# A change to a kernel

A Trainium2 kernel in raw Bass. Each change is traced through the code before it is run; then its result is given, and at the end why.

## The kernel

This version passes the check below. Parts that the changes do not touch are left out, as marked.

~~~python
from contextlib import ExitStack
import numpy as np
import concourse.bass as bass
from concourse import mybir
from concourse.alu_op_type import AluOpType as ALU
ACT = mybir.ActivationFunctionType
F32 = mybir.dt.float32
F32R = mybir.dt.float32r
BF16 = mybir.dt.bfloat16
U32 = mybir.dt.uint32
AX = mybir.AxisListType
P = 128
NB, L, DM = 2, 512, 512
T = NB * L
TT = T // P
KD = DM // P
EPS = 1e-5
G, H, PH, NS, KC = 8, 64, 64, 128, 4
HG = H // G
CG = HG * PH
MG = CG // P
MC = MG + 2
CH = L // P
HT = NB * H + 16
NPI = MG + MC + MG
NR, EB = 16, 4
NT = 2 * T // P + NR - 1
# ... lines 28 to 34 stand in the diff
NA, RK = 64, 16
def phase_semaphores(nc, ctx, tag):
    taken = []
    def sem(name):
        taken.append(nc.alloc_semaphore(f"{tag}_{name}"))
        return taken[-1]
# ... lines 41 to 51 left out
def layernorm_phase(nc, x_dram, xT, ident, x_res, tag, s_acc=None, ahead=None, ident_dram=None, xn_dram=None, x1_dram=None):
    with ExitStack() as ctx:
        sb = lambda n, s, d=F32: ctx.enter_context(nc.sbuf_tensor(f"{tag}_{n}", s, d))
        sem = phase_semaphores(nc, ctx, tag)
# ... lines 56 to 65 left out
        half = sb("half", [P, TT])
# ... lines 67 to 152 left out
        def _(dve):
# ... lines 154 to 162 left out
            def low(i):
                dve.wait_ge(hi_done, i + 1)
                part = (slice(None), slice(None), slice(i * P, (i + 1) * P))
# ... lines 166 to 210 left out
def small_phase(nc, w_small, small_bias, a_log, w_pieces, xT, ident, wx, wg, dtT, daz_dram, din_dram, route_dram):
    with ExitStack() as ctx:
        sb = lambda n, s, d=F32: ctx.enter_context(nc.sbuf_tensor(f"sm_{n}", s, d))
        sem = phase_semaphores(nc, ctx, "sm")
        pieces = [(wx, m) for m in range(MC)] + [(wg, m) for m in range(MG)]
# ... lines 216 to 222 left out
        v, ab, e, u, lnu, d, r, mx, z, dA, first, din = (sb(n, [P, L]) for n in (
# ... lines 224 to 314 left out
        def _(dve):
# ... lines 316 to 325 left out
            for b in range(NB):
                dve.wait_ge(pe_z, b + 1)
                rows = slice(b * H, (b + 1) * H)
# ... lines 329 to 364 left out
def ssm_phase(nc, w_pieces, conv_par, d_par, n_par, xT, ident, wx, wg, dtT, daz_dram, din_dram, s_acc):
    with ExitStack() as ctx:
        sb = lambda n, s, d=F32: ctx.enter_context(nc.sbuf_tensor(f"ss_{n}", s, d))
        sem = phase_semaphores(nc, ctx, "ss")
        two = lambda n, s: [sb(f"{n}{i}", s, F32R) for i in range(2)]
# ... lines 370 to 388 left out
        S = sb("S", [P, 2, CG])
# ... lines 390 to 396 left out
        half = sb("half", [P, 1])
# ... lines 398 to 402 left out
        py = ctx.enter_context(nc.psum_tensor("ss_py", [P, 2, MG, P], F32))
# ... lines 404 to 408 left out
        proj, gatep, tr, cb, ds, yp, ssq, outp = (sem(n) for n in (
            "proj", "gatep", "tr", "cb", "ds", "yp", "ssq", "outp"))
# ... lines 411 to 418 left out
        row = lambda dram, i: dram[bass.ds(i, 1)].rearrange("a p n -> p (a n)")
        O, X, GT = 0, MG, MG + MC
# ... lines 421 to 968 left out
def moe_phase(nc, w_gu, w_dn, route_par, xn_dram, y_dram, route_dram, xT, ident, f_acc):
    with ExitStack() as ctx:
        sb = lambda n, s, d=F32: ctx.enter_context(nc.sbuf_tensor(f"mo_{n}", s, d))
        sem = phase_semaphores(nc, ctx, "mo")
# ... lines 973 to 988 left out
        tiles = sb("tiles", [P, NR])
        upto = sb("upto", [P, NR])
        before = sb("before", [P, NR])
        place = sb("place", [P, TT, NR])
        pick = sb("pick", [P, 2, TT, NR])
        at = sb("at", [P, 2, TT])
# ... lines 995 to 1015 left out
        px = ctx.enter_context(nc.psum_tensor("mo_px", [P, 2, 512], F32))
        ld_w = [sem(f"ld_w{i}") for i in range(NW)]
        ld_first, first_high, first_low = [sem("ld_first0"), sem("ld_first1")], sem("first_high"), sem("first_low")
        gp, up, sl_d, af_d, ah_d, al_d, guh, gul, dnh, dnl = (sem(n) for n in (
# ... lines 1020 to 1071 left out
        def _(pe):
# ... lines 1073 to 1094 left out
            def down(t):
                pe.wait_ge(atl_d, t + 1)
                pe.wait_ge(rdl_d, t + 1)
                if t >= 2:
                    pe.wait_ge(y_d, t - 1)
                matmul3(pe, pd[:, t % 2, :], both(aT, slice(None), t % 2), both(rdn, slice(None), t % 2), True, True).then_inc(dt_p, 1)
# ... lines 1101 to 1159 left out
        def _(act):
            def high(e):
                dst = gu[0][:, e % 2].rearrange("p k n -> p (k n)")
# ... lines 1163 to 1247 left out
        def _(dve):
            done = [0]
# ... lines 1250 to 1290 left out
            def inverse():
                every = [P, 2 * TT, 32]
                then(dve.tensor_tensor(in_tile[:], io[:, 0:32].unsqueeze(1).to_broadcast(every), tile_of[:].unsqueeze(2).to_broadcast(every), ALU.is_equal))
                for j in range(2):
                    part = in_tile[:, j * TT:(j + 1) * TT, :]
# ... lines 1296 to 1326 left out
            def shared(u):
# ... lines 1328 to 1340 left out
                part = (slice(None), e, slice(b * L, (b + 1) * L))
# ... lines 1342 to 1360 left out
            for n, (i, j) in enumerate(pairs):
                if j == 0:
                    dve.wait_ge(f_d, i + 1)
                else:
                    dve.wait_ge(f_add, n)
# ... lines 1366 to 1372 stand in the diff
        stage = sb("stage", [P, 2, KD, DM])
        w = [wq] + [[sb(f"{n}{i}", [P, KD, DM], F32R) for i in range(2)] for n in ("wk", "wv")]
        rot = sb("rot", [P, P])
        cos = sb("cos", [P, L])
        sin = sb("sin", [P, L])
        raw = sb("raw", [P, 2, L])
# ... lines 1379 to 1386 stand in the diff
        lg = sb("lg", [P, TT, NA])
        v8 = sb("v8", [P, TT, 2, 8])
# ... lines 1389 to 1394 left out
        pq = ctx.enter_context(nc.psum_tensor("qk_pq", [P, 2, 512], F32))
        pr = ctx.enter_context(nc.psum_tensor("qk_pr", [P, 2, 512], F32))
        pl = ctx.enter_context(nc.psum_tensor("qk_pl", [P, 2, 512], F32))
# ... lines 1398 to 1405 stand in the diff
        items = [(b, i, m) for b in range(NB) for i in range(2) for m in range(KD)]
        N = len(items)
        @block.sync
        def _(sp):
            for i, src in ((1, w_k), (2, w_v)):
                sp.dma_start(stage[:, i - 1].rearrange("p k n -> p (k n)"), src).then_inc(ld[i - 1], 16)
                if i == 1:
                    for dst, src in ((rot[:], rot_dram), (cos[:], cos_dram), (sin[:], sin_dram)):
# ... lines 1414 to 1432 stand in the diff
                pe.wait_ge(raw_d, n + 1)
                if n >= 2:
                    pe.wait_ge(t1_d, n - 1)
                if n == 0:
                    pe.wait_ge(ldc, 48)
                pe.matmul(pr[:, n % 2, :], rot[:], raw[:, n % 2, :], start=True, stop=True).then_inc(rotd, 1)
# ... lines 1439 to 1457 left out
            for i in range(TT):
# ... lines 1459 to 1479 left out
                last.then_inc(vp, 1)
        @block.scalar
        def _(act):
            def first_part(n):
                act.wait_ge(qr_d, n + 1)
# ... lines 1485 to 1493 stand in the diff
            high(1)
            for n in range(N):
                if n == KD:
                    high(2)
                    act.wait_ge(ld_r, 16)
                    act.activation(wr[0][:], wr_in[:], ACT.Copy).then_inc(rh_d, 1)
                act.wait_ge(proj, n + 1)
                if n >= 2:
# ... lines 1502 to 1517 stand in the diff
                    act.wait_ge(sh_d, TT)
                    act.activation(ex[:], sh[:], ACT.Exp).then_inc(ex_d, 1)
                act.wait_ge(vp, i + 1)
                act.activation(V1[:, i, :, 0:HD], pq[:, i % 2, :].rearrange("p (h d) -> p h d", d=HD), ACT.Copy).then_inc(v_d, 1)
        @block.gpsimd
        def _(pool):
# ... lines 1524 to 1527 left out
            for n in range(N):
# ... lines 1529 to 1532 left out
                if n == KD + 2:
                    pool.wait_ge(rh_d, 1)
                    pool.tensor_tensor(wr[1][:], wr_in[:], wr[0][:].bitcast(F32), ALU.subtract).then_inc(rl_d, 1)
                if n == 2 * KD:
                    pool.memset(V1[:], 1.0).then_inc(vz, 1)
                pool.wait_ge(raw_d, n + 1)
# ... lines 1539 to 1544 stand in the diff
                dve.wait_ge(rotd, n + 1)
                if n == 0:
                    dve.wait_ge(ldc, 48)
                if n >= 2:
                    dve.wait_ge(qr_d, n - 1)
                dve.tensor_tensor(t1[:, n % 2, :], pr[:, n % 2, :], sin[:], ALU.mult).then_inc(t1_d, 1)
            def total(n):
                dve.wait_ge(t1_d, n + 1)
# ... lines 1553 to 1578 stand in the diff
                ins.then_inc(chain, 1)
                dve.wait_ge(chain, links[0])
# ... lines 1581 to 1583 left out
            for i in range(TT):
                dve.wait_ge(lg_d, i + 1)
                link(dve.max(v8[:, i, 0, :], lg[:, i, :]))
                dve.tensor_scalar(sh[:, i, :], lg[:, i, :], v8[:, i, 0, 0:1], None, ALU.subtract).then_inc(sh_d, 1)
# ... lines 1588 to 1591 left out
            dve.wait_ge(ex_d, 1)
            link(dve.tensor_tensor(tk[:], tk[:], ex[:], ALU.mult))
# ... lines 1594 to 1603 stand in the diff
        second = lambda n, s, at: nc.alloc_sbuf_tensor_at(f"fi_{n}", s, F32R, offset=at)
        NU = NB * HN // HU
        UB = NU // NB
        NP = NU // 2
# ... lines 1608 to 1628 stand in the diff
        ons = [sb(f"on{i}", [P, KD, L], F32R) for i in range(2)]
        gb = sb("gb", [P, 2, L])
        hf1 = sb("hf1", [P, KT // 2, L])
        hs_low = second("hs_low0", [P, KT, L], x1_at)
        hs_low1 = [second("hs_low1", [P, KT // 2, L], s_acc_at + KT // 2 * L * 4),
# ... lines 1634 to 1647 stand in the diff
        ldp = [sem(f"ldp{i}") for i in range(RING)]
        ldg = [sem("ldg0"), sem("ldg1")]
        ldx = [sem(f"ldx{i}") for i in range(4)]
        s1, mx_d, cm_d, part_d, mt, np_d, s2, ex_d, pv, oT_d = (sem(n) for n in (
            "s1", "mx_d", "cm_d", "part_d", "mt", "np_d", "s2", "ex_d", "pv", "oT_d"))
        wh_d, wl_d, bh_d, bl_d, hp, hg_d = (sem(n) for n in (
# ... lines 1654 to 1659 left out
        packed = [sem("packed0"), sem("packed1")]
        st = [sem("st0"), sem("st1")]
# ... lines 1662 to 1681 stand in the diff
        for i in range(TH):
            fill[OUT0 + i // 2].append(("o", i))
        weigh_late = (OUT0 + 2, OUT0 + 3)
        uses = [("d", 0), ("d", 1)] + [u for v in range(NU - 2) for u in fill[v]]
# ... lines 1686 to 1690 left out
        h_low = lambda b, k: hs_low1[2 * k // KT][:, k % (KT // 2), :] if b else hs_low[:, k, :]
        hs = lambda b, k, t: (hs_high[:, KT * b + k, tile(t)], h_low(b, k)[:, tile(t)])
        s_of = lambda i: s_acc[:, i, :] if i < TH else s_last[:, i - TH, :]
        out_bank = {i: (p1[:, i % 2, :], ph[:, i % 2, :])[i // 2 % 2] for i in range(TH, TT)}
        up_bank = [px[:], p2[:, 0, :], p2[:, 1, :], po[:]]
# ... lines 1696 to 1707 stand in the diff
                        sp.wait_ge(wl_d, n - RING + 1)
                    else:
                        sp.wait_ge(bl_d, n - RING - NAO + 1)
                kind, k = pieces[n]
                src = {"a": lambda: w_ab[k], "b": lambda: w_ab[KT + k], "o": lambda: w_o[:, k * DM:(k + 1) * DM]}[kind]()
                sp.dma_start(stage[:, n % RING, :], src).then_inc(ldp[n % RING], 16)
            def ranks(i):
                a = slice(i * NA // KT, (i + 1) * NA // KT)
                sp.dma_start(g_ranks.rearrange("(a r) t -> a r t", r=RK)[a],
                             g_dram[a].unsqueeze(1).to_broadcast([NA // KT, RK, T])).then_inc(spread[i % 2], 16)
            def gates(n):
                i, b = n // NB, n % NB
                sp.wait_ge(spread[i % 2], 16 * (i // 2 + 1))
                if n >= 2:
                    sp.wait_ge(hg_d, n - 1)
# ... lines 1723 to 1732 stand in the diff
                sp.wait_ge(bounced[w % 2], 16 * (w // 2 + 1))
                heads = rows_dram[w % 2].rearrange("(c x r) t -> x c r t", x=2, r=HD)
                for x, dst in enumerate((num, den)):
                    sp.dma_start(dst[(w % 2) * HU * HD:(w % 2 + 1) * HU * HD, w // 2 % 2, :], heads[x]).then_inc(packed[w % 2], 16)
            def residual(i):
                if i == 0:
                    sp.wait_ge(pv, NU)
                if i >= 4:
                    sp.wait_ge(re_d, i - 3)
                sp.dma_start(xr[:, i % 4, :], x1_dram[tile(i), :]).then_inc(ldx[i % 4], 16)
# ... lines 1743 to 1757 stand in the diff
            for v in range(NU):
                if v + 3 < NU:
                    load(v + 3)
                if v + 3 < N:
# ... lines 1762 to 1781 left out
            for i in range(2):
# ... lines 1783 to 1829 stand in the diff
            def use_free(n):
                if n >= 2:
                    kind, i = uses[n - 2]
                    pe.wait_ge(hg_d if kind == "d" else f_d, i + 1)
            def down(n, k):
                i, b = n // NB, n % NB
# ... lines 1836 to 1842 stand in the diff
                    last.then_inc(hp, 1)
            def output(i, k):
                if i < TH:
                    at = uses.index(("o", i))
                    dst = ph[:, at % 2, :]
# ... lines 1848 to 1851 left out
                else:
                    dst = out_bank[i]
# ... lines 1854 to 1864 left out
            def up(i):
# ... lines 1866 to 1870 left out
                elif i == 3:
                    pe.wait_ge(oT_d, NU)
                else:
                    pe.wait_ge(ga_d, i - 3)
                for k in range(KT):
                    if i % TH == 0:
                        pe.wait_ge(hl_d[b], k + 1)
                    if i == 0:
# ... lines 1879 to 1906 stand in the diff
            up(0)
            for i in range(TH, TT):
# ... lines 1909 to 1914 left out
        @block.scalar
# ... lines 1916 to 1930 stand in the diff
                    act.wait_ge(packed[v % 2], 16 * 2 * (v // 2))
                act.activation(oT[:, v % 2, :], po[:], ACT.Copy).then_inc(oT_d, 1)
            def split_high(n):
                kind, k = pieces[n]
                act.wait_ge(ldp[n % RING], 16 * (n // RING + 1))
                if kind == "a" and k >= 2:
                    act.wait_ge(hp, NB * (k - 1))
                if kind == "o":
                    act.wait_ge(pv, UB)
                act.activation(target(0, n), stage[:, n % RING, :], ACT.Copy).then_inc(wh_d, 1)
# ... lines 1941 to 1945 left out
            def high_h(b, k):
                act.wait_ge(s2, BK * (NU - 2 + 2 * b))
                act.wait_ge(hg_d, NB * k + b + 1)
                act.activation(hs_high[:, KT * b + k, :], hf(NB * k + b), ACT.Copy).then_inc(hh_d[b], 1)
            def copy_output(i):
                act.wait_ge(fo, i + 1)
                if i >= TH:
                    act.wait_ge(pv, NU)
                act.activation(s_of(i), ph[:, uses.index(("o", i)) % 2, :] if i < TH else out_bank[i], ACT.Copy).then_inc(f_d, 1)
            def gate(i):
                act.wait_ge(fp, i + 1)
# ... lines 1957 to 1964 stand in the diff
                    weigh(v, s)
# ... lines 1966 to 1997 left out
        def _(pool):
            def split_low(n):
                pool.wait_ge(wh_d, n + 1)
                pool.tensor_tensor(target(1, n), stage[:, n % RING, :], target(0, n).bitcast(F32), ALU.subtract).then_inc(wl_d, 1)
# ... lines 2002 to 2010 left out
            def low_tile(t):
                pool.wait_ge(oht_d, t + 1)
                pool.tensor_tensor(ons[1][:, KD - 1, tile(t)], num[:, 1, tile(t)], ons[0][:, KD - 1, tile(t)].bitcast(F32),
                                   ALU.subtract).then_inc(olt_d, 1)
            def low_h(k):
                pool.wait_ge(hh_d[0], k + 1)
                pool.tensor_tensor(h_low(0, k), hf(NB * k), hs_high[:, k, :].bitcast(F32), ALU.subtract).then_inc(hl_d[0], 1)
            def maxima_parts(w):
# ... lines 2019 to 2025 stand in the diff
                pool.wait_ge(part_d, 4 * w + 2)
# ... lines 2027 to 2034 stand in the diff
                    maxima_parts(v + 1)
# ... lines 2036 to 2057 left out
        def _(dve):
            def reduce(w, s):
                n = BK * w + s
                dve.wait_ge(s1, n + 1)
# ... lines 2062 to 2079 stand in the diff
                dve.tensor_tensor(hf(n), ph[:, uses.index(("d", n)) % 2, :], gb[:, n % 2, :], ALU.mult).then_inc(hg_d, 1)
            def invert(p, i):
# ... lines 2082 to 2085 left out
            def split_b(k):
                dve.wait_ge(ldp[(NAO + k) % RING], 16 * ((NAO + k) // RING + 1))
# ... lines 2088 to 2097 left out
            def result(i):
# ... lines 2099 to 2102 left out
                dve.tensor_tensor(pr[:, i % 2, :], s_of(i), ga[:, i % 2, :], ALU.mult).then_inc(pr_d, 1)
                dve.wait_ge(pr_d, i + 1)
                dve.wait_ge(ldx[i % 4], 16 * (i // 4 + 1))
# ... lines 2106 to 2115 stand in the diff
                combine(w)
            weigh(0)
            for v in range(NU):
                if v < NU - 1 and v + 1 not in weigh_late:
# ... lines 2120 to 2143 left out
def build_program(nc, x, w_small, small_bias, a_log, route_par, ident_dram, w_pieces,
                  conv_par, d_par, n_par, w_gu, w_dn, w_q, w_k, w_v, w_o, rot, cos, sin, mask,
                  w_r, w_ab, out):
    scratch = lambda n, s, d=F32: nc.dram_tensor(n, s, d, kind="Internal").ap()
    daz_dram = scratch("daz_dram", (TT, H, P))
    din_dram = scratch("din_dram", (TT, H, P))
# ... lines 2150 to 2157 stand in the diff
    x1_dram = scratch("x1_dram", (T, DM))
    with ExitStack() as ctx:
        sb = lambda n, s, d=F32: ctx.enter_context(nc.sbuf_tensor(n, s, d))
        ident = sb("ident", [P, P])
        xT = [sb(f"xT{i}", [P, KD, T], F32R) for i in range(2)]
        s_acc = sb("s_acc", [P, TT, DM])
        s_acc_at = nc.sbuf_base - TT * DM * 4
        layernorm_phase(nc, x, xT, ident, None, "n0", s_acc, ident_dram=ident_dram, xn_dram=xn_dram)
        with ExitStack() as layer:
# ... lines 2167 to 2170 left out
            small_phase(nc, w_small, small_bias, a_log, w_pieces, xT, ident, wx, wg, dtT, daz_dram, din_dram, route_dram)
            ssm_phase(nc, w_pieces, conv_par, d_par, n_par, xT, ident, wx, wg, dtT, daz_dram, din_dram, s_acc)
# ... lines 2173 to 2184 stand in the diff
    I, GN = H * PH, G * NS
    def kmajor(rows):
        return rows.reshape(-1, KD, P).transpose(2, 1, 0)
# ... lines 2188 to 2192 left out
    pieces = [out_w, tiles(per_group(I, CG)), tiles(per_group(2 * I, NS)), tiles(per_group(2 * I + GN, NS)), tiles(per_group(0, CG))]
# ... lines 2194 to 2212 left out
    mask = np.where(np.arange(P)[None, :] > np.arange(P)[:, None], np.float32(-1e30), np.float32(0))
# ... lines 2214 to 2250 left out
~~~

## The check

Each version is built for the chip and then run in the instruction-level simulator with its race detector on. The run must end, and the outputs must be finite and agree with the reference within bounds. A version can fail by a data race, a semaphore race, a deadlock, NaN or inf, wrong values, a read of memory that it has not written, or a refusal by the build. The simulator fills memory that was never written with NaN and refuses most reads of bytes that still belong to an earlier tile.

## Change 1, to the kernel above

~~~diff
--- before.py
+++ after.py
@@ -28,7 +28,7 @@
 NW, NX, NY = 9, 5, 3
 HN, HD, HU = 32, 16, 4
 TH = L // P
-RUNS = (3, 2, 1)
+RUNS = (2, 1)
 KB = HD * sum(RUNS)
 KR = KB + 3
 NEG = -3.0e38
@@ -1366,7 +1366,15 @@
                 dve.wait_ge(back[n % NG], 16 * (n // NG + 1))
                 dve.scalar_tensor_tensor(f_acc[:, i, :], yg[n % NG], route_wt[:, i, j:j + 1], f_acc[:, i, :],
                                          ALU.mult, ALU.add).then_inc(f_add, 1)
-def qkv_phase(nc, wq, w_k, w_v, rot_dram, cos_dram, sin_dram, w_r, xT, ident, V1, q_stack, k_stack, g_dram):
+def load_unit(sp, QK, q_stack, k_stack, w, done):
+    UB, SB = HN // HU, QK.shape[1]
+    b, m = w // UB, w % UB
+    for x, src in enumerate((q_stack, k_stack)):
+        rows = src[b, m // 2].rearrange("a (d h) t -> (a d) h t", d=HD)
+        for o in range(2):
+            h = m % 2 * HU + o
+            sp.dma_start(QK[P // 2 * o:P // 2 * o + KB, w % SB, x].bitcast(F32), rows[:, h:h + HU - 1:2, :]).then_inc(done, 16)
+def qkv_phase(nc, wq, w_k, w_v, rot_dram, cos_dram, sin_dram, w_r, xT, ident, V1, q_stack, k_stack, g_dram, QK, w_ab, wa, mask_dram, identb, maskb):
     with ExitStack() as ctx:
         sb = lambda n, s, d=F32: ctx.enter_context(nc.sbuf_tensor(f"qk_{n}", s, d))
         sem = phase_semaphores(nc, ctx, "qk")
@@ -1379,8 +1387,7 @@
         t1 = sb("t1", [P, 2, L])
         t2 = sb("t2", [P, 2, L])
         qr = sb("qr", [P, 2, L])
-        r1 = sb("r1", [P, 2, L])
-        parts = sb("parts", [P, 2, 3, L], BF16)
+        parts = sb("parts", [P, 2, 2, L], F32R)
         wr_in = sb("wr_in", [P, KD, NA])
         wr = [sb(f"wr{i}", [P, KD, NA], F32R) for i in range(2)]
         lgT = sb("lgT", [NA, T])
@@ -1398,8 +1405,10 @@
         ld_r, chain, rh_d, rl_d, lp, lT_d, tr, lg_d, gates_d, ex_d, sh_d, gt, gT_d, g_st = (sem(n) for n in (
             "ld_r", "chain", "rh_d", "rl_d", "lp", "lT_d", "tr", "lg_d", "gates_d", "ex_d", "sh_d", "gt", "gT_d", "g_st"))
         ld = [sem(f"ld{i}") for i in range(2)]
-        ldc, proj, rotd, raw_d, t1_d, t2_d, qr_d, p1_d, r1_d, p2_d, p3_d, vp, v_d, vz = (sem(n) for n in (
-            "ldc", "proj", "rotd", "raw_d", "t1_d", "t2_d", "qr_d", "p1_d", "r1_d", "p2_d", "p3_d", "vp", "v_d", "vz"))
+        ldc, proj, rotd, raw_d, t1_d, t2_d, qr_d, p1_d, p2_d, vp, v_d, vz = (sem(n) for n in (
+            "ldc", "proj", "rotd", "raw_d", "t1_d", "t2_d", "qr_d", "p1_d", "p2_d", "vp", "v_d", "vz"))
+        ld_a, ah_d, al_d = [sem("ld_a0"), sem("ld_a1")], sem("ah_d"), sem("al_d")
+        ld_m, const_d, ld_qk = sem("ld_m"), sem("const_d"), sem("ld_qk")
         st = [sem("st0"), sem("st1")]
         wh_d, wl_d = sem("wh_d"), [sem(f"wl_d{i}") for i in range(2)]
         block = ctx.enter_context(nc.Block())
@@ -1414,19 +1423,27 @@
                         sp.dma_start(dst, src).then_inc(ldc, 16)
             sp.dma_start(wr_in[:].rearrange("p k n -> p (k n)"), w_r).then_inc(ld_r, 16)
             for n, (b, i, m) in enumerate(items):
-                sp.wait_ge(p3_d, n + 1)
                 sp.wait_ge(p1_d, n + 1)
                 sp.wait_ge(p2_d, n + 1)
                 at = 0
                 for r in RUNS:
-                    src = parts[:, n % 2, 0:r] if i == 0 else parts[:, n % 2, 3 - r:4 - r].to_broadcast([P, r, L])
+                    src = (parts[:, n % 2, 0:r] if i == 0 else parts[:, n % 2, 2 - r:3 - r].to_broadcast([P, r, L])).bitcast(F32)
                     sp.dma_start((q_stack, k_stack)[i][b, m, at:at + r].rearrange("a p t -> p a t"), src).then_inc(st[n % 2], 16)
                     at += r
+            sp.wait_ge(qr_d, N)
+            for k in range(2):
+                sp.dma_start(t1[:, k, :], w_ab[k]).then_inc(ld_a[k], 16)
+            sp.dma_start(t2[:, 0, 0:2 * P], mask_dram).then_inc(ld_m, 16)
+            sp.wait_ge(proj, N)
+            sp.wait_ge(wl_d[1], 1)
+            for i in range(2):
+                sp.wait_ge(st[i], 16 * len(RUNS) * N // 2)
+            for w in range(3):
+                load_unit(sp, QK, q_stack, k_stack, w, ld_qk)
             sp.wait_ge(gT_d, TT)
             sp.dma_start(g_dram, gT[:]).then_inc(g_st, 16)
             sp.wait_ge(g_st, 16)
-            for i in range(2):
-                sp.wait_ge(st[i], 16 * len(RUNS) * N // 2)
+            sp.wait_ge(ld_qk, 16 * 4 * 3)
         @block.tensor
         def _(pe):
             def rotate(n):
@@ -1485,9 +1502,6 @@
                 if n >= 2:
                     act.wait_ge(st[n % 2], 16 * len(RUNS) * (n // 2))
                 act.activation(parts[:, n % 2, 0, :], qr[:, n % 2, :], ACT.Copy).then_inc(p1_d, 1)
-            def second_part(n):
-                act.wait_ge(r1_d, n + 1)
-                act.activation(parts[:, n % 2, 1, :], r1[:, n % 2, :], ACT.Copy).then_inc(p2_d, 1)
             def high(i):
                 act.wait_ge(ld[i - 1], 16)
                 act.activation(w[i][0][:], stage[:, i - 1], ACT.Copy).then_inc(wh_d, 1)
@@ -1502,16 +1516,15 @@
                     act.wait_ge(rotd, n - 1)
                     act.wait_ge(t2_d, n - 1)
                 act.activation(raw[:, n % 2, :], pq[:, n % 2, :], ACT.Copy).then_inc(raw_d, 1)
-                if n >= 2:
-                    second_part(n - 2)
                 if n:
                     first_part(n - 1)
-            second_part(N - 2)
             first_part(N - 1)
-            second_part(N - 1)
             for b in range(NB):
                 act.wait_ge(lp, b + 1)
                 act.activation(lgT[:, b * L:(b + 1) * L], pl[0:NA, b, :], ACT.Copy).then_inc(lT_d, 1)
+            for k in range(2):
+                act.wait_ge(ld_a[k], 16)
+                act.activation(wa[0][:, k, :], t1[:, k, :], ACT.Copy).then_inc(ah_d, 1)
             act.wait_ge(vz, 1)
             for i in range(TT):
                 if i == TT - 3:
@@ -1539,6 +1552,9 @@
                 if n >= 2:
                     pool.wait_ge(qr_d, n - 1)
                 pool.tensor_tensor(t2[:, n % 2, :], raw[:, n % 2, :], cos[:], ALU.mult).then_inc(t2_d, 1)
+            for k in range(2):
+                pool.wait_ge(ah_d, k + 1)
+                pool.tensor_tensor(wa[1][:, k, :], t1[:, k, :], wa[0][:, k, :].bitcast(F32), ALU.subtract).then_inc(al_d, 1)
         @block.vector
         def _(dve):
             def rotary(n):
@@ -1553,26 +1569,19 @@
                 dve.wait_ge(t2_d, n + 1)
                 if n >= 2:
                     dve.wait_ge(p1_d, n - 1)
-                    dve.wait_ge(r1_d, n - 1)
+                    dve.wait_ge(p2_d, n - 1)
                 dve.tensor_tensor(qr[:, n % 2, :], t1[:, n % 2, :], t2[:, n % 2, :], ALU.add).then_inc(qr_d, 1)
-            def first_rest(n):
+            def second_part(n):
                 dve.wait_ge(p1_d, n + 1)
-                if n >= 2:
-                    dve.wait_ge(p3_d, n - 1)
-                    dve.wait_ge(p2_d, n - 1)
-                dve.tensor_tensor(r1[:, n % 2, :], qr[:, n % 2, :], parts[:, n % 2, 0, :], ALU.subtract).then_inc(r1_d, 1)
-            def third_part(n):
-                dve.wait_ge(p2_d, n + 1)
-                dve.tensor_tensor(parts[:, n % 2, 2, :], r1[:, n % 2, :], parts[:, n % 2, 1, :], ALU.subtract).then_inc(p3_d, 1)
+                dve.tensor_tensor(parts[:, n % 2, 1, :], qr[:, n % 2, :], parts[:, n % 2, 0, :].bitcast(F32), ALU.subtract).then_inc(p2_d, 1)
             for n in range(N + 1):
                 if n < N:
                     rotary(n)
                 if n:
-                    first_rest(n - 1)
+                    second_part(n - 1)
                 if n < N:
                     total(n)
-                if n:
-                    third_part(n - 1)
+            dve.tensor_copy(identb[:], ident[:]).then_inc(const_d, 1)
             links = [0]
             def link(ins):
                 links[0] += 1
@@ -1594,10 +1603,13 @@
             link(dve.tensor_reduce(sm[:], tk[:], AX.X, ALU.add))
             link(dve.reciprocal(sm[:], sm[:]))
             dve.tensor_tensor(tk[:], tk[:], sm[:].to_broadcast([P, TT, NA]), ALU.mult).then_inc(gates_d, 1)
+            dve.wait_ge(ld_m, 16)
+            for x in range(2):
+                dve.tensor_copy(maskb[:, :, x, :], t2[:, 0, 0:2 * P].rearrange("p (a c) -> p a c", c=P)).then_inc(const_d, 1)
             for i in range(TT):
                 dve.wait_ge(gt, i + 1)
                 dve.tensor_copy(gT[:, i * P:(i + 1) * P], pl[0:NA, i % 2, 0:P]).then_inc(gT_d, 1)
-def final_phase(nc, q_stack, k_stack, V1, w_o, w_ab, mask_dram, ident, xT, s_acc, x1, V1_at, s_acc_at, x1_at, x1_dram, g_dram, g_ranks, rows_dram, out):
+def final_phase(nc, q_stack, k_stack, V1, w_o, w_ab, wa, identb, maskb, QK, xT, s_acc, x1, V1_at, s_acc_at, x1_at, x1_dram, g_dram, g_ranks, rows_dram, out):
     with ExitStack() as ctx:
         sb = lambda n, s, d=F32: ctx.enter_context(nc.sbuf_tensor(f"fi_{n}", s, d))
         sem = phase_semaphores(nc, ctx, "fi")
@@ -1608,21 +1620,17 @@
         SB, BK, NS1, RING = 4, 10, 2, 3
         KT = NA * RK // P
         N = NB * KT
-        QK = sb("QK", [P, SB, 2, HU, L], BF16)
-        hs_high = second("hs_high", [P, N, L], nc.sbuf_base - N * L * 4)
-        QS = [QK[0:KR, q, 0] for q in range(SB)]
-        KS = [QK[0:KR, q, 1] for q in range(SB)]
+        QK_at = nc.sbuf_base
+        sb("QK", [P, SB, 2, HU // 2, L])
+        hs_high = second("hs_high", [P, N, L], QK_at)
+        half = lambda o, n=P // 2: slice(P // 2 * o, P // 2 * o + n)
         stage = sb("stage", [P, RING, DM])
-        wa = [sb(f"wa{i}", [P, 2, DM], F32R) for i in range(2)]
-        mask_in = sb("mask_in", [P, 2, P])
-        maskb = sb("maskb", [P, 2, P], BF16)
-        identb = sb("identb", [P, P], BF16)
-        mx = sb("mx", [P, 2, TH, HU])
-        blk = sb("blk", [P, 2, HU, TH])
-        mrest = sb("mrest", [P, TH, HU])
-        parts = sb("parts", [P, 2, TH, 3, HU], BF16)
-        nparts = sb("nparts", [3 * HU, 2, L], BF16)
-        PT = sb("PT", [P, 3, 5 * L])
+        mx = sb("mx", [P, 2, TH, 2, HU // 2])
+        blk = sb("blk", [P, 2, 2, HU // 2, TH])
+        mrest = sb("mrest", [P, TH, 2, HU // 2])
+        parts = sb("parts", [P, 2, TH, 2, 3, HU // 2], BF16)
+        nparts = sb("nparts", [3 * HU, L])
+        PT = sb("PT", [P, 15, L])
         oT = sb("oT", [P, 2, L])
         num = sb("num", [P, 2, L])
         den = sb("den", [P, 2, L])
@@ -1634,14 +1642,13 @@
                    second("hs_low2", [P, KT // 2, L], nc.sbuf_base - KT // 2 * L * 4)]
         wb = [t[:].rearrange("p k t -> p (k t)").rearrange("p (n c) -> p n c", c=L) for t in xT]
         wo = [second(f"wo{i}", [P, KD, DM], V1_at + i * KD * DM * 4) for i in range(2)]
-        spare = PT[:].rearrange("p s c -> p (s c)").rearrange("p (n c) -> p n c", c=L)
-        s_last, xr, ga, pr, res = (spare[:, i:j] for i, j in ((0, 4), (4, 8), (8, 10), (10, 12), (12, 14)))
+        s_last, xr, ga, pr, res = (PT[:, i:j] for i, j in ((0, 4), (4, 8), (8, 10), (10, 12), (12, 14)))
         p1 = ctx.enter_context(nc.psum_tensor("fi_p1", [P, 2, 512], F32))
         p2 = ctx.enter_context(nc.psum_tensor("fi_p2", [P, 2, 512], F32))
         po = ctx.enter_context(nc.psum_tensor("fi_po", [P, 512], F32))
         px = ctx.enter_context(nc.psum_tensor("fi_px", [P, 512], F32))
         ph = ctx.enter_context(nc.psum_tensor("fi_ph", [P, 2, 512], F32))
-        ldc, const_d, rows_d = sem("ldc"), sem("const_d"), sem("rows_d")
+        neg_d, rows_d = sem("neg_d"), [sem("rows_d0"), sem("rows_d1")]
         spread = [sem("spread0"), sem("spread1")]
         ldq = [sem(f"ldq{i}") for i in range(SB)]
         ldm = [sem(f"ldm{i}") for i in range(SB)]
@@ -1662,20 +1669,23 @@
         block = ctx.enter_context(nc.Block())
         tile = lambda t: slice(t * P, (t + 1) * P)
         def bank(s):
-            h = 2 * (s // 5)
-            return [[(h, 0)], [(h + 1, 0)], [(h, 1), (h, 3)], [(h + 1, 1), (h + 1, 3)], [(h, 2), (h + 1, 2)]][s % 5]
+            o, kind = s % 2, s // 2
+            if kind == 4:
+                return [(o, 2), (2 + o, 2)]
+            g = kind // 2
+            return [(2 * g + o, 3), (2 * g + o, 1)] if kind % 2 else [(2 * g + o, 0)]
         place = {}
         for s in range(BK):
             at = 0
             for h, j in bank(s):
-                place[h, j] = (s // 5, s % 5 * L + at)
+                place[h, j] = (s, at)
                 at += L - j * P
-        pieces = [("a", k) for k in range(KT - 1)] + [("o", 0), ("o", 1), ("o", 2), ("a", KT - 1), ("o", 3)]
+        pieces = [("a", k) for k in range(2, KT - 1)] + [("o", 0), ("o", 1), ("o", 2), ("a", KT - 1), ("o", 3)]
         NAO = len(pieces)
         pieces += [("b", k) for k in range(KT)]
         piece_no = {p: n for n, p in enumerate(pieces)}
-        split_in = {0: (2,), 2: (3,), 4: (4,), 6: (5,), 8: (6, 7), 9: (8, 9), 10: (10, 11)}
-        load_in = {0: (3, 4), 1: (5,), 3: (6,), 5: (7,), 7: (8,), 9: (9, 10), 10: (11, 12), 11: (13, 14), 14: (15, 16, 17), 15: (18, 19)}
+        split_in = {0: (0,), 2: (1,), 4: (2,), 6: (3,), 8: (4, 5), 9: (6, 7), 10: (8, 9)}
+        load_in = {1: (3,), 3: (4,), 5: (5,), 7: (6,), 9: (7, 8), 10: (9, 10), 11: (11, 12), 14: (13, 14, 15), 15: (16, 17)}
         target = lambda i, n: {"a": lambda k: wa[i][:, k % 2, :], "o": lambda k: wo[i][:, k, :], "b": lambda k: wb[i][:, k, :]}[pieces[n][0]](pieces[n][1])
         OUT0 = UB + 3
         fill = {v: [("d", v + 2)] for v in range(NU - 2)}
@@ -1696,12 +1706,9 @@
         @block.sync
         def _(sp):
             def load(w):
-                b, m, q = w // UB, w % UB, w % SB
                 if w >= SB:
                     sp.wait_ge(s2, BK * (w - SB + 1))
-                for dst, src in ((QS[q], q_stack), (KS[q], k_stack)):
-                    rows = src[b, m // 2].rearrange("a (d h) t -> (a d) h t", d=HD)
-                    sp.dma_start(dst[0:KB, :, :], rows[:, m % 2 * HU:(m % 2 + 1) * HU, :]).then_inc(ldq[q], 16)
+                load_unit(sp, QK, q_stack, k_stack, w, ldq[w % SB])
             def piece(n):
                 if n >= RING:
                     if n - RING < NAO:
@@ -1723,10 +1730,13 @@
                 sp.dma_start(gb[:, n % 2, :], g_ranks[i * P:(i + 1) * P, b * L:(b + 1) * L]).then_inc(ldg[n % 2], 16)
             def maxima_rows(w):
                 sp.wait_ge(np_d, w + 1)
-                for i in range(3):
-                    sp.dma_start(QS[w % SB][KB + i:KB + i + 1, :, :], nparts[i * HU:(i + 1) * HU, w % 2, :]).then_inc(ldm[w % SB], 16)
+                for o in range(2):
+                    sp.dma_start(QK[P // 2 * o + KB:P // 2 * o + KR, w % SB, 0].bitcast(F32), nparts[6 * o:6 * o + 6, :]).then_inc(ldm[w % SB], 16)
             def pack(w):
                 sp.wait_ge(oT_d, w + 1)
+                if w == 0:
+                    for o in range(2):
+                        sp.wait_ge(rows_d[o], 16 * SB)
                 if w >= 4:
                     sp.wait_ge(ol_d, w // 2 - 1)
                 sp.dma_start(rows_dram[w % 2], oT[:, w % 2, :]).then_inc(bounced[w % 2], 16)
@@ -1743,15 +1753,15 @@
             def store(i):
                 sp.wait_ge(re_d, i + 1)
                 sp.dma_start(out[tile(i), :], res[:, i % 2, :]).then_inc(st[i % 2], 16)
-            load(0)
-            sp.dma_start(mask_in[:].rearrange("p a t -> p (a t)"), mask_dram).then_inc(ldc, 16)
-            piece(0)
-            load(1)
             ranks(0)
-            piece(1)
-            piece(2)
-            load(2)
+            sp.wait_ge(neg_d, 1)
+            for o in range(2):
+                for q in range(SB):
+                    sp.dma_start(QK[P // 2 * o + KB:P // 2 * o + KR, q, 1].bitcast(F32),
+                                 num[0:3, 0:1, :].to_broadcast([3, HU // 2, L])).then_inc(rows_d[o], 16)
             ranks(1)
+            for n in range(RING):
+                piece(n)
             gates(0)
             gates(1)
             maxima_rows(0)
@@ -1783,47 +1793,59 @@
                 sp.wait_ge(st[i], 16 * TT // 2)
         @block.tensor
         def _(pe):
-            def maxima(w, s):
-                q, n = w % SB, BK * w + s
-                if s == 0:
-                    pe.wait_ge(ldq[q], 16 * 2 * (w // SB + 1))
-                if n >= 2:
-                    pe.wait_ge(mx_d, n - 1)
+            def masked(dst, which, done):
+                for d in dst:
+                    pe.matmul(d, identb[:], maskb[:, which, 0:d.shape[1], :], start=False, stop=True).then_inc(done, 1)
+            def diagonal(p, kind, first):
+                blocks = p.rearrange("p (a c) -> p a c", c=P)
+                if kind == 4:
+                    return blocks[:, 0 if first else 1:4:2, :]
+                if kind % 2:
+                    return blocks[:, 0:2, :] if first else blocks[:, 0:4:3, :]
+                return blocks[:, 0:1, :] if first else blocks[:, 3:4, :]
+            def maxima(w, slot):
+                q, n = w % SB, BK * w + 2 * slot
+                if slot == 0 and w >= 3:
+                    pe.wait_ge(ldq[q], 16 * 4 * ((w - 3) // SB + 1))
+                pe.wait_ge(mx_d, n)
                 at = 0
-                for h, j in bank(s):
-                    i, c = TH - 1 - j, L - j * P
-                    pe.matmul(p1[:, n % 2, at:at + c], QS[q][0:KB, h, tile(i)], KS[q][0:KB, h, 0:c], start=True, stop=False)
+                for e in range(len(bank(2 * slot))):
+                    for o in range(2):
+                        h, j = bank(2 * slot + o)[e]
+                        i, c = TH - 1 - j, L - j * P
+                        pe.matmul(p1[:, o, at:at + c], QK[half(o, KB), q, 0, h // 2, tile(i)], QK[half(o, KB), q, 1, h // 2, 0:c],
+                                  start=(e == 0), stop=False)
                     at += c
-                    last = pe.matmul(p1[:, n % 2, at - P:at], identb[:], maskb[:, 0, :], start=False, stop=True)
-                last.then_inc(s1, 1)
+                masked([diagonal(p1[:, o, :], slot, False) for o in range(2)], 0, s1)
             def turn_maxima(w):
                 pe.wait_ge(part_d, 4 * (w + 1))
                 pe.wait_ge(np_d, w)
                 for i in range(TH):
-                    last = pe.matmul(px[0:3 * HU, tile(i)], parts[:, w % 2, i].rearrange("p a h -> p (a h)"), identb[:],
+                    last = pe.matmul(px[0:3 * HU, tile(i)], parts[:, w % 2, i].rearrange("p o a g -> p (o a g)"), identb[:],
                                      start=True, stop=True)
                 last.then_inc(mt, 1)
-            def scores(v, s):
-                q, n = v % SB, BK * v + s
-                if s == 0:
-                    pe.wait_ge(ldm[q], 48 * (v // SB + 1))
-                if n >= 2:
-                    pe.wait_ge(ex_d, n - 1)
+            def scores(v, slot):
+                q, n = v % SB, BK * v + 2 * slot
+                if slot == 0:
+                    pe.wait_ge(ldm[q], 32 * (v // SB + 1))
+                pe.wait_ge(ex_d, n)
                 at = 0
-                for h, j in bank(s):
-                    c = L - j * P
-                    pe.matmul(p2[:, n % 2, at:at + c], KS[q][:, h, tile(j)], QS[q][:, h, j * P:L], start=True, stop=False)
-                    last = pe.matmul(p2[:, n % 2, at:at + P], identb[:], maskb[:, 1, :], start=False, stop=True)
+                for e in range(len(bank(2 * slot))):
+                    for o in range(2):
+                        h, j = bank(2 * slot + o)[e]
+                        c = L - j * P
+                        pe.matmul(p2[:, o, at:at + c], QK[half(o, KR), q, 1, h // 2, tile(j)], QK[half(o, KR), q, 0, h // 2, j * P:L],
+                                  start=(e == 0), stop=False)
                     at += c
-                last.then_inc(s2, 1)
+                masked([diagonal(p2[:, o, :], slot, True) for o in range(2)], 1, s2)
             def values(v, j):
                 if j == 0:
                     pe.wait_ge(ex_d, BK * (v + 1))
                     pe.wait_ge(oT_d, v)
                 for c in range(HU):
-                    pair, at = place[c, j]
+                    s, at = place[c, j]
                     last = pe.matmul(po[32 * c:32 * c + 32, j * P:L], V1[:, v // UB * TH + j, v % UB * HU + c, :],
-                                     PT[:, (2 * v + pair) % 3, at:at + L - j * P],
+                                     PT[:, (BK * v + s) % 15, at:at + L - j * P],
                                      start=(j == 0), stop=(j == TH - 1), skip_group_check=True)
                 if j == TH - 1:
                     last.then_inc(pv, 1)
@@ -1836,7 +1858,8 @@
                 at = uses.index(("d", n))
                 if k == 0:
                     use_free(at)
-                    pe.wait_ge(wl_d, piece_no["a", i] + 1)
+                    if i >= 2:
+                        pe.wait_ge(wl_d, piece_no["a", i] + 1)
                 last = matmul3(pe, ph[:, at % 2, :], both(wa, slice(None), i % 2, tile(k)),
                                both(xT, slice(None), k, slice(b * L, (b + 1) * L)), k == 0, k == KD - 1)
                 if k == KD - 1:
@@ -1879,28 +1902,29 @@
                         pe.wait_ge(bl_d, k + 1)
                     last = matmul3(pe, up_bank[i % 4], hs(b, k, i % TH), both(wb, slice(None), k), k == 0, k == KT - 1)
                 last.then_inc(fp, 1)
-            pe.wait_ge(const_d, 2)
             for w in range(2):
-                for s in range(BK):
+                for s in range(BK // 2):
                     maxima(w, s)
-                    if w == 1 and s == 5:
+                    if w == 1 and s == 3:
                         turn_maxima(0)
-                    if s % 2 and s < 2 * KD:
-                        down(w, s // 2)
-            pe.wait_ge(rows_d, 1)
+                    if s < KD:
+                        down(w, s)
+            for o in range(2):
+                pe.wait_ge(rows_d[o], 16 * SB)
             for v in range(NU):
                 steps = [(f, u, k) for f, u in fill.get(v, ()) for k in range(KD)]
                 if v == NU - 1:
                     steps = [("o", i, k) for k in range(2) for i in range(TH, TT)]
-                for s in range(BK):
+                for s in range(BK // 2):
                     if v + 2 < NU:
                         maxima(v + 2, s)
-                    if s == 4 and v + 1 < NU:
+                    scores(v, s)
+                    if s == 2 and v + 1 < NU:
                         turn_maxima(v + 1)
-                    scores(v, s)
-                    if 1 <= s <= TH and v:
-                        values(v - 1, s - 1)
-                    for f, u, k in steps[s * len(steps) // BK:(s + 1) * len(steps) // BK]:
+                    if v:
+                        for j in ((0,), (1, 2, 3), (), (), ())[s]:
+                            values(v - 1, j)
+                    for f, u, k in steps[2 * s * len(steps) // BK:2 * (s + 1) * len(steps) // BK]:
                         down(u, k) if f == "d" else output(u, k)
             for j in range(TH):
                 values(NU - 1, j)
@@ -1916,15 +1940,15 @@
         def _(act):
             def keep_rows(w):
                 act.wait_ge(mt, w + 1)
-                if w >= 2:
-                    act.wait_ge(ldm[(w - 2) % SB], 48 * ((w - 2) // SB + 1))
-                act.activation(nparts[:, w % 2, :], px[0:3 * HU, :], ACT.Copy).then_inc(np_d, 1)
+                if w:
+                    act.wait_ge(ldm[(w - 1) % SB], 32 * ((w - 1) // SB + 1))
+                act.activation(nparts[:], px[0:3 * HU, :], ACT.Copy).then_inc(np_d, 1)
             def weigh(v, s):
-                n, k = BK * v + s, 2 * v + s // 5
+                n = BK * v + s
                 act.wait_ge(s2, n + 1)
-                if k >= 3 and s % 5 == 0:
-                    act.wait_ge(pv, (k - 3) // 2 + 1)
-                act.activation(PT[:, k % 3, s % 5 * L:(s % 5 + 1) * L], p2[:, n % 2, :], ACT.Exp, scale=HD ** -0.5).then_inc(ex_d, 1)
+                if s % 5 == 0 and n >= 15:
+                    act.wait_ge(pv, (n - 15) // BK + 1)
+                act.activation(PT[:, n % 15, :], p2[:, n % 2, :], ACT.Exp, scale=HD ** -0.5).then_inc(ex_d, 1)
             def copy_values(v):
                 act.wait_ge(pv, v + 1)
                 if v >= 2:
@@ -1957,8 +1981,6 @@
                 if i >= 2:
                     act.wait_ge(pr_d, i - 1)
                 act.activation(ga[:, i % 2, :], up_bank[i % 4], ACT.Silu, scale=2.0).then_inc(ga_d, 1)
-            split_high(0)
-            split_high(1)
             keep_rows(0)
             for v in range(NU):
                 for s in range(BK):
@@ -2019,7 +2041,7 @@
                 pool.wait_ge(cm_d, 2 * (w + 1))
                 if w >= 2:
                     pool.wait_ge(mt, w - 1)
-                part = lambda a: parts[:, w % 2, :, a, :]
+                part = lambda a: parts[:, w % 2, :, :, a, :]
                 pool.tensor_copy(part(0), mx[:, w % 2]).then_inc(part_d, 1)
                 pool.wait_ge(part_d, 4 * w + 1)
                 pool.tensor_tensor(mrest[:], mx[:, w % 2], part(0), ALU.subtract).then_inc(part_d, 1)
@@ -2027,8 +2049,6 @@
                 pool.tensor_copy(part(1), mrest[:]).then_inc(part_d, 1)
                 pool.wait_ge(part_d, 4 * w + 3)
                 pool.tensor_tensor(part(2), mrest[:], part(1), ALU.subtract).then_inc(part_d, 1)
-            split_low(0)
-            split_low(1)
             maxima_parts(0)
             for v in range(NU):
                 if v + 1 < NU:
@@ -2062,18 +2082,18 @@
                 if s == 0 and w >= 2:
                     dve.wait_ge(part_d, 4 * (w - 1))
                 src = p1[:, n % 2, :]
-                h, j = bank(s)[0]
-                if j == 0:
-                    dst = mx[:, w % 2, TH - 1, h:h + 1]
-                elif j == 1:
-                    dst, src = blk[:, w % 2, h, :], src.rearrange("p (a c) -> p a c", c=P)
+                o, kind = s % 2, s // 2
+                if kind == 4:
+                    dst, src = mx[:, w % 2, 1, o, :], src.rearrange("p (a c) -> p a c", c=2 * P)
+                elif kind % 2:
+                    dst, src = blk[:, w % 2, o, kind // 2, :], src.rearrange("p (a c) -> p a c", c=P)
                 else:
-                    dst, src = mx[:, w % 2, 1, h:h + 2], src.rearrange("p (a c) -> p a c", c=2 * P)
+                    dst = mx[:, w % 2, TH - 1, o, kind // 2:kind // 2 + 1]
                 dve.tensor_reduce(dst, src, AX.X, ALU.max).then_inc(mx_d, 1)
             def combine(w):
                 dve.wait_ge(mx_d, BK * (w + 1))
-                dve.tensor_reduce(mx[:, w % 2, 2, :], blk[:, w % 2, :, 0:3], AX.X, ALU.max).then_inc(cm_d, 1)
-                dve.tensor_copy(mx[:, w % 2, 0, :], blk[:, w % 2, :, 3]).then_inc(cm_d, 1)
+                dve.tensor_reduce(mx[:, w % 2, 2], blk[:, w % 2, :, :, 1:4], AX.X, ALU.max).then_inc(cm_d, 1)
+                dve.tensor_copy(mx[:, w % 2, 0], blk[:, w % 2, :, :, 0]).then_inc(cm_d, 1)
             def weigh(n):
                 dve.wait_ge(ldg[n % 2], 16 * (n // 2 + 1))
                 dve.wait_ge(hp, n + 1)
@@ -2106,10 +2126,7 @@
                 if i >= 2:
                     dve.wait_ge(st[i % 2], 16 * (i // 2))
                 dve.tensor_tensor(res[:, i % 2, :], pr[:, i % 2, :], xr[:, i % 4, :], ALU.add).then_inc(re_d, 1)
-            dve.tensor_copy(identb[:], ident[:]).then_inc(const_d, 1)
-            dve.memset(QK[KB:KR, :, 1], -1.0).then_inc(rows_d, 1)
-            dve.wait_ge(ldc, 16)
-            dve.tensor_copy(maskb[:], mask_in[:]).then_inc(const_d, 1)
+            dve.memset(num[0:3, 0, :], -1.0).then_inc(neg_d, 1)
             for w in range(2):
                 for s in range(BK):
                     reduce(w, s)
@@ -2150,8 +2167,8 @@
     xn_dram = scratch("xn_dram", (T, DM))
     y_dram = scratch("y_dram", (NT * P, DM))
     route_dram = scratch("route_dram", (P, 4 * TT))
-    q_stack = scratch("q_stack", (NB, KD, sum(RUNS), P, L), BF16)
-    k_stack = scratch("k_stack", (NB, KD, sum(RUNS), P, L), BF16)
+    q_stack = scratch("q_stack", (NB, KD, sum(RUNS), P, L))
+    k_stack = scratch("k_stack", (NB, KD, sum(RUNS), P, L))
     g_dram = scratch("g_dram", (NA, T))
     g_ranks = scratch("g_ranks", (NA * RK, T))
     rows_dram = scratch("rows_dram", (2, P, L))
@@ -2173,12 +2190,16 @@
         x1 = sb("x1", [P, TT, DM])
         x1_at = nc.sbuf_base - TT * DM * 4
         moe_phase(nc, w_gu, w_dn, route_par, xn_dram, y_dram, route_dram, xT, ident, x1)
-        with nc.sbuf_tensor("V1", [P, TT, HN, 2 * HD], F32) as V1:
+        with nc.sbuf_tensor("V1", [P, TT, HN, 2 * HD], F32) as V1, ExitStack() as layer2:
             V1_at = nc.sbuf_base - TT * HN * 2 * HD * 4
+            wa = [layer2.enter_context(nc.sbuf_tensor(f"wa{i}", [P, 2, DM], F32R)) for i in range(2)]
+            identb = layer2.enter_context(nc.sbuf_tensor("identb", [P, P], BF16))
+            maskb = layer2.enter_context(nc.sbuf_tensor("maskb", [P, 2, 2, P], BF16))
+            QK = nc.alloc_sbuf_tensor_at("QK", [P, 4, 2, HU // 2, L], F32R, offset=nc.sbuf_base)
             with nc.sbuf_tensor("wq0", [P, KD, DM], F32R) as wq0, nc.sbuf_tensor("wq1", [P, KD, DM], F32R) as wq1:
                 layernorm_phase(nc, x, xT, ident, x1, "n1", s_acc, (w_q, wq0, wq1), x1_dram=x1_dram)
-                qkv_phase(nc, (wq0, wq1), w_k, w_v, rot, cos, sin, w_r, xT, ident, V1, q_stack, k_stack, g_dram)
-            final_phase(nc, q_stack, k_stack, V1, w_o, w_ab, mask, ident, xT, s_acc, x1, V1_at, s_acc_at, x1_at, x1_dram, g_dram, g_ranks, rows_dram, out)
+                qkv_phase(nc, (wq0, wq1), w_k, w_v, rot, cos, sin, w_r, xT, ident, V1, q_stack, k_stack, g_dram, QK, w_ab, wa, mask, identb, maskb)
+            final_phase(nc, q_stack, k_stack, V1, w_o, w_ab, wa, identb, maskb, QK, xT, s_acc, x1, V1_at, s_acc_at, x1_at, x1_dram, g_dram, g_ranks, rows_dram, out)
 def layouts(d):
     a = {k: np.asarray(v) for k, v in d.items()}
     W = a["L0_attn_in_proj_w"]
~~~

### Trace

1. Hunks in order.
- `RUNS` (3,2,1) to (2,1): KB 48, KR 51.
- New `load_unit`; `qkv_phase` gains QK, w_ab, wa, mask, identb, maskb.
- r1 dropped; parts become two F32R parts; semaphores r1_d and p3_d go, while ld_a, ah_d, al_d, ld_m, const_d and ld_qk come.
- SP reuses t1 and t2, then loads units 0 to 2.
- ACT, Pool and DVE split w_ab and build identb and maskb.
- `final_phase`: QK in two partition halves; PT [P,15,L]; nparts single-buffered; new `bank`, `pieces`, -1 rows, paired PE slots and reduces.
- q_stack and k_stack become F32; V1's scope gains wa, identb, maskb and QK.

2. Which bytes does QK cover in the qkv phase? It takes 4·2·2·512·4 = 32768 B from the base where wq0 and wq1 (8192 B each) begin, with `stage` (16384 B) the next printed allocation. A unit slot is 8192 B, so slots 0, 1 and 2 are wq0, wq1 and stage[:,0]. Before the loads SP waits `proj` N = 16, after which the q and k projections have read wq and wk. Those k projections need wk's low part, so stage[:,0] has been read. V weights lie in w[2], outside QK. Both `st` waits ask for 16·2·16/2 = 256, the sum of 8 items × 2 DMAs × 16, so the stacks are in DRAM. The 12 loads give 192, the final wait. Closed.

3. Are t1 and t2 free for w_ab and the mask? SP waits `qr_d` N, and the last `total` reads both. ACT waits ld_a[k] before reading t1, Pool waits ah_d k+1, DVE waits ld_m. SP issues these before any wait for gT_d, so no cycle appears.

4. Parts ring. `second_part(n)` on DVE has no st wait of its own; does it overwrite parts[:, n%2, 1] under a DMA? It waits p1_d n+1, and ACT's `first_part(n)` waited 32·(n//2) on st[n%2] first. For n=2 that is 32, item 0's two DMAs. qr slot reuse waits p1_d and p2_d n-1. At n=16 only `second_part(15)` runs. The products are q0k0+q1k0 and q0k1, the usual three terms.

5. Layout in `load_unit`: `h:h+3:2` gives heads o and o+2 in half o, index h//2. Rows (a d) = 3·16 = 48, at partitions 0–47 and 64–111. Destination [48,2,512] equals the source. The F32 bitcasts keep SP's DMAs from casting; the Trainium skill's DMA page says a float32r destination always casts and that only GpSimd DMAs may cast.

6. Rows 48–50. DVE sets num[0:3,0,:] to -1; SP waits neg_d and broadcasts [3,2,512] into x=1 of four slots in each half. rows_d[o] reaches 64, and PE waits 64 before any scores. `pack(0)` waits it before overwriting num. Later unit loads touch only 48 rows. For x=0, nparts row order is (o,a,g); rows 6o..6o+5 fold into [3,2,512] in that order. ldm gains 32 per unit, matching PE's wait and ACT's wait before rewriting nparts.

7. Banks. Slot 1: j=3 takes columns 0–127, j=1 takes 128–511. Maxima diagonals are the last blocks, 0 and 3: `0:4:3`. Score diagonals are the first blocks, 0 and 1: `0:2`. Slot 4 gives 1,3 and 0,2. Slots 0 and 2 give 3 and 0. Does `start=(e == 0)` lose data? The first matmul clears the bank's bits, and the second in disjoint columns finds them clear and overwrites; this is the PSUM page's idiom in the Trainium skill. The mask then adds. Half o always writes bank o, so concurrent row halves use different banks; the mask matmul spans all rows and follows both.

8. Counts: each slot gives s1 two increments, so n = 10w+2·slot+o is met by n+1. Waiting `mx_d` n empties both banks before reuse. DVE destinations: kind 1 gives blk[..,o,0,:], block 0 to mx row 0 and blocks 1–3 to row 2; kind 4 gives row 1; kinds 0 and 2 row 3. All four rows are written before Pool reads them after cm_d.

9. PT ring: n=15 reuses slot 0, wait pv ≥ 1; n=20 pv ≥ 1; n=25 pv ≥ 2; n=30 pv ≥ 2. Values of v-1 finish in PE slot 1, before scores slot 2, so n=15 (v=1, s=5) cannot block its own release. PE slot k waits ex_d 10v+2k, met by ACT s=2k-1. turn_maxima(v+1) now follows scores slot 2, which needs ex_d 10v+4. ACT's place for keep_rows is left out, so no cycle can be shown there.

10. Loads: maxima(3) waits ldq[3] 64, w=4 ldq[0] 64, w=7 ldq[3] 128. All agree with four DMAs a load. load(4) waits s2 ≥ 10, after maxima(0) and scores(0). hs_high for b=0 covers slots 0 and 1 and waits s2 ≥ 140, after units 12 and 13; b=1 waits 160.

11. Pieces: a2..a6,o0,o1,o2,a7,o3 is ten, then eight b, 18 in all. split_in is the old list shifted by two, and so is load_in but for the entry of v=0, which is dropped. piece(3) at v=1 waits wl_d ≥ 1, met by split 0 at v=0. piece(13) gives bl_d ≥ 1. wa for k=0,1 is ready from the qkv phase; down(4) waits piece 0. The first overwrite of wa[0] waits hp 2.

12. wa[1] is written last by Pool and nobody waits al_d. Is PE's read ordered? Only the phase end orders it; the left-out lines hold that, and moe's last f_acc add likewise crosses a phase boundary with no later wait on f_add printed.

13. Space. Old final printed tensors sum to 221952 B; new 221440. The qkv phase grows by 9472-2048 = 7424, to 212736 B printed plus about 14.4 KB implied by rest, tk, sh, ex, gT and sm, near 227100. The old final size shows a limit of at least 221952; the 224 KiB partition is 229376. It fits under that, though a smaller reserve cannot be excluded.

14. Nothing printed breaks. The riskiest access is the early load of units 0–2 over wq and stage[:,0], closed by `sp.wait_ge(proj, N)`. Remaining doubt lies in the builder's view of F32R operands filled by DMA, the space margin, and the unseen keep_rows position. The forecast is a pass.

Verdict before the run: it passes the check (chance of passing: 72 in 100).

### Result

The version passed the check.

## Why change 1 passed

A near version failed with a data race:

~~~text
PsumBankConflict: PSUM bank conflict (core 0): PE WRITE(fi_p1) and the earlier PE WRITE(fi_p1) both use PSUM bank 0, partitions 0-31, and nothing orders them: the earlier instruction is PE instruction #5229 and engine PE is only synchronized with PE instructions through #5226. PSUM collision: two Tensor Engine matmuls from different row tiles (stationary operands at SBUF partitions 0 and 64, tiling mode 64x128) write the same PSUM bank quadrant (partitions 0-127 and 0-127) without ordering. The PE array runs different row tiles of one tiling mode concurrently; on trn2 this is NRT error 1004 (PSUM_COLLISION) at 4 or more fp32 columns per matmul and silently wrong sums at 1-2 columns.
[cut]
~~~

From that version to this one:

~~~diff
--- before.py
+++ after.py
@@ -1795,12 +1795,6 @@
         def _(pe):
             def masked(dst, which, done):
-                for x in range(2):
-                    for o in range(2):
-                        rows = half((o + x) % 2)
-                        n = [int(v) for v in dst[o].shape[1:]]
-                        rhs = maskb[rows, which, 0:n[0], :]
-                        last = pe.matmul(dst[o], identb[rows, :], rhs, start=False, stop=(x == 1))
-                        if x == 1:
-                            last.then_inc(done, 1)
+                for d in dst:
+                    pe.matmul(d, identb[:], maskb[:, which, 0:d.shape[1], :], start=False, stop=True).then_inc(done, 1)
             def diagonal(p, kind, first):
                 blocks = p.rearrange("p (a c) -> p a c", c=P)
~~~

The easiest place to break is the mask added to the paired score banks. The two partition halves of `QK` act as two row tiles, and half `o` always writes bank `o`: `p1[:, o, at:at + c]` from `QK[half(o, KB), ...]`. The Trainium skill's PSUM page says TensorE writes from different row tiles into one bank and quadrant collide unless ordered. The mask has to reach both banks, and `pe.matmul(d, identb[:], maskb[:, which, 0:d.shape[1], :], start=False, stop=True)` does so with all 128 partitions as stationary rows. It is therefore no 64-row tile running beside another.

The near version cut the mask into halves, `rows = half((o + x) % 2)`, and issued `pe.matmul(dst[o], identb[rows, :], rhs, ...)` for both values of `x`. Each bank then received writes from both row tiles, with no wait between them. Its message names exactly that: stationary operands at SBUF partitions 0 and 64, tiling mode 64x128, both writing `fi_p1` bank 0, the earlier instruction being PE instruction #5229, with PE synchronized only through #5226. Which loop trip supplied the pair is not named; a half-row mask matmul against the other half's write is likely. The lines that differ are only the body of `masked`.

On a chip. No chip run of this version is shown, and a pass in the simulator leaves that open.

The trace in hindsight. The forecast was right. Step 7 decided it: half `o` keeps to bank `o`, and the mask matmul "spans all rows and follows both". It names the protection but states the order without citing a rule for full-row matmuls after row tiles; the run supports it. Step 14 ranks the early load of units 0–2 as the riskiest access. That is a judgement, and the near run points elsewhere: it failed on `fi_p1`, where only the body of `masked` differs. Step 10's wait for load(4), BK·1 = 10, recounts correctly. Steps 9, 12 and 13 rested partly on left-out lines: the place of `keep_rows`, the phase end for `al_d`, and sizes not printed. The pass settles the build's space and F32R doubts for this build.

To carry over. When matmuls are split into row tiles by partition half, check for each PSUM bank which row tiles write it, including small added terms such as a mask, and whether a wait or an explicit drain separates them.
